# A change to a kernel

A Trainium2 kernel in raw Bass. Each change is traced through the code before it is run; then its result is given, and at the end why.

## The inputs

From the reference program:

~~~python
kernel_name = 'mk_adaln_ffn_d2_seqx_r4_e41d29'
~~~

The reference program's inputs, by name, type and shape:

~~~text
x: float32 [128, 64, 1024]
cond_512: float32 [128, 128]
L0_cond_weights: float32 [4, 64, 64, 3]
L0_cond_biases: float32 [4, 64]
L0_cond_mod_w: float32 [4, 64, 128]
L0_cond_mod_b: float32 [4, 64]
L0_ffn_A: float32 [4, 16, 1024]
L0_ffn_B: float32 [4, 1024, 16]
L0_ffn_Wr: float32 [4, 1024]
L1_cond_weights: float32 [4, 64, 64, 3]
L1_cond_biases: float32 [4, 64]
L1_cond_mod_w: float32 [4, 64, 128]
L1_cond_mod_b: float32 [4, 64]
L1_ffn_base_W: float32 [1024, 1024]
L1_ffn_router_W: float32 [8, 1024]
L1_ffn_lora_A: float32 [8, 1024, 16]
L1_ffn_lora_B: float32 [8, 16, 1024]
~~~

## The kernel

This version passes the check below. Parts that the changes do not touch are left out, as marked.

~~~python
from contextlib import ExitStack
import concourse.bass as bass
from concourse import mybir
F32 = mybir.dt.float32
F32R = mybir.dt.float32r
ALU = mybir.AluOpType
ACT = mybir.ActivationFunctionType
AX_X = mybir.AxisListType.X
P = 128
HALF = 64
PAD_LOGIT = -3.0e38
def build(nc, x, cond_t, conv_t, conv_b, mod_t, mod_b, ffn0_t, lora_b0, ffn1_t, lora_b1, experts, out):
    B, C, L = x.shape
    K = conv_t.shape[3]
    NL = conv_b.shape[2]
    (E0, E1), R = experts, lora_b0.shape[0] // experts[0]
    NPAIR = B // 2
    H = L // 2
    SCALE = 1.0 / float((C * K ** 2) ** 0.5)
    EPS = 1e-8
    N0 = E0 * R
    N1 = E1 * R
    PROJ0 = N0 + E0
    MIDS1 = N1 + E1
    WC = L + MIDS1
    KT = L // P
    IB = KT // 2
# ... lines 28 to 32 left out
    with ExitStack() as ctx:
        def sb(name, shape, dt=F32):
            return ctx.enter_context(nc.sbuf_tensor(name, shape, dt))
        def psum(name, shape):
            return ctx.enter_context(nc.psum_tensor(name, shape, F32))
        def sem(name):
            return ctx.enter_context(nc.semaphore(name))
        def sem_gs(name):
            return [[sem(f"{name}_g{g}_s{s}") for s in range(2)] for g in range(2)]
        def sem_gsl(name, layers):
            return [[[sem(f"{name}_g{g}_s{s}_l{l}") for l in range(layers)] for s in range(2)] for g in range(2)]
        TILES = {0: 0, 1: 2, 3: 6}
        NT = 10
        cw = [sb(f"conv_w_{h}", [P, 2, NT, P], F32R) for h in ("hi", "lo")]
        R2 = sb("layer2_w", [P, 2, 2, P])
        CV = sb("tiles_value", [P, 3 * 2 * P])
        CT = [sb(f"tiles_{h}", [P, 3 * 2 * P], F32R) for h in ("hi", "lo")]
# ... lines 50 to 56 left out
        PS = [sb(f"p_shifted_{h}", [P, 2, H + 2], F32R) for h in ("hi", "lo")]
        P3_ODD = H + 3
        P3 = [sb(f"p3_{h}", [P, 2, 2 * P3_ODD], F32R) for h in ("hi", "lo")]
        V = sb("layer_value", [P, 2, 2, H + 1])
        Y = sb("conv_out", [P, 2, H])
        yT = [sb(f"y_t_{h}", [P, KT, P], F32R) for h in ("hi", "lo")]
        XN = sb("x_rows_sb", [P, L])
        X1 = sb("x1_rows", [P, L])
        NTAB = 10
# ... lines 66 to 72 left out
        G = [sb("gated0_twice", [P, 2, N0]), sb("gated1", [P, 1, N1])]
        GT = [[sb(f"gated{g}_t_{h}", [P, P], F32R) for h in ("hi", "lo")] for g in range(2)]
# ... lines 75 to 81 left out
        gate_e = sb("gate_exp", [P, 2, 8])
# ... lines 83 to 91 left out
        SM_MIDS = (0, 136)
        SM_GT = 0
        SM_END = 416
# ... lines 95 to 117 left out
        value_done = sem_gsl("value_done", 3)
# ... lines 119 to 138 left out
        gated_done = [sem(f"gated_done_g{g}") for g in range(2)]
# ... lines 140 to 153 left out
        FL = 2 * NL
# ... lines 155 to 170 left out
        UP = {(-1, 0): (0, 1, 3), (0, 0): (3, 3, 1), (1, 0): (1, 0, 0),
              (-1, 1): (0, 0, 1), (0, 1): (1, 3, 3), (1, 1): (3, 1, 0)}
        UP_KEYS = list(UP)
        DOWN = {-2: (1, 0, 0), -1: (3, 1, 0), 0: (3, 3, 1), 1: (1, 3, 3), 2: (0, 1, 3), 3: (0, 0, 1)}
        DOWN_KEYS = list(DOWN)
        def fixed_quads():
            a = {(0, 0): None, (1, 0): 0, (0, 1): 0, (1, 1): 1}
            b = {(0, 0): 1, (1, 0): 2, (0, 1): 2, (1, 1): None}
            return [a, b]
        def adjoint_quads():
            res = []
            for top in (-1, 1):
                for j in (-1, 0):
                    res.append({(kh, mh): UP_KEYS.index((top - mh - j, kh)) if abs(top - mh - j) <= 1 else None
                                for kh in range(2) for mh in range(2)})
            return res
        def layer2_quads():
            a = {(0, 0): 0, (1, 0): 1, (0, 1): None, (1, 1): 0}
            b = {(0, 0): 2, (1, 0): None, (0, 1): 1, (1, 1): 2}
            return [a, b]
        def down_quads():
            res = []
            for j in range(4):
                d = {}
                for kh in range(2):
                    for mh in range(2):
                        pos = 2 * (j - 1) + (1 - kh)
                        h = pos - 2 * (1 - mh)
                        d[(kh, mh)] = DOWN_KEYS.index(h) if h in DOWN else None
                res.append(d)
            return res
        def n_of(g, it):
            return it + 1 if g == 0 else it
        def wait(eng, s, count):
            if isinstance(count, int) and count <= 0:
                return
            eng.wait_ge(s, count)
        def groups(it):
            if isinstance(it, int) and it == 0:
                return (0,)
            if isinstance(it, int) and it >= NPAIR:
                return (1,) if it == NPAIR else ()
            return (0, 1)
        def iterations(eng, body):
            body(0)
            body(1)
            with eng.Fori(2, NPAIR - 1) as it:
                body(it)
            body(NPAIR - 1)
            body(NPAIR)
        VALUE_N = (1, 6, 1)
        AFTER_BANK0, AFTER_ENDS = 5, 3
        LO_N = (1, 3)
        GATE_STEPS = (10, 13)
        N_PADS = 16
        def p3_top(h, s):
            return P3[h][0:C, s, 0:2 * (P3_ODD - 1)].rearrange("p (v m) -> p v m", v=2)[:, :, 0:H + 1]
        def p3_bottom(h, s, v):
            a = (P3_ODD, 0)[v]
            return P3[h][C:P, s, a:a + H]
# ... lines 231 to 245 left out
        WIDE = 3 + KT + 2
        EARLY = 8
        block = ctx.enter_context(nc.Block())
        @block.sync
        def _(sp):
# ... lines 251 to 259 left out
            def load_wide(j):
                _, buf, src = wide_part(j, 0)
                if j >= 2:
                    sp.wait_ge(su_wl, j - 1)
                sp.dma_start(buf, src).then_inc(ld_wide[j % 2], 16)
# ... lines 265 to 267 left out
            def load_doubled(it):
                if 0 not in groups(it):
                    return
                for s in range(2):
                    if isinstance(it, int) and it == 1:
                        sp.wait_ge(p0_ready[0][s], 1)
                    else:
                        wait(sp, p0_ready[1][s], it - 1)
                    src = x_rows[bass.ds(it * P + s * C, C), :]
                    sp.dma_start(X2[0:C, s, 1:L + 1], src).then_inc(x2_loaded[s], 16)
                    sp.dma_start(X2[C:P, s, 0:L], src).then_inc(x2_loaded[s], 16)
            def load_rows(it):
                if 0 not in groups(it):
                    return
                wait(sp, x1_kept, it * 32)
                sp.dma_start(XN[:, :], x_rows[bass.ds(it * P, P), :]).then_inc(xn_loaded, 16)
            load_doubled(0)
# ... lines 285 to 288 left out
            def body(it):
                load_doubled(it + 1)
                if 0 in groups(it):
                    if 0 in groups(it + 1):
                        for s in range(2):
                            sp.wait_ge(p0_ready[0][s], it + 2)
                    for b in range(2):
                        sp.wait_ge(x1_done[b], it + 1)
                    for s in range(2):
                        src = XN[s * C:(s + 1) * C, :]
                        sp.dma_start(X2[0:C, s, 1:L + 1], src).then_inc(x1_doubled[s], 16)
                        sp.dma_start(X2[C:P, s, 0:L], src).then_inc(x1_doubled[s], 16)
                if 1 in groups(it):
                    sp.wait_ge(out_done, it)
                    sp.dma_start(out_rows[bass.ds((it - 1) * P, P), :], Yf).then_inc(out_stored, 16)
                if 0 in groups(it):
                    for s in range(2):
                        rows = slice(s * C, (s + 1) * C)
                        sp.dma_start(X1[rows, :], XN[rows, :]).then_inc(x1_kept, 16)
                    for s in range(2):
                        sp.wait_ge(x1_doubled[s], (it + 1) * 32)
                    load_rows(it + 1)
# ... lines 311 to 313 left out
        def _(pool):
            nc.gpsimd.memset(ident[:, :], 0.0).then_inc(pool_step, 1)
            pool.wait_ge(pool_step, 1)
            nc.gpsimd.affine_select(out=ident[:, :], in_=ident[:, :], compare_op=ALU.not_equal, fill=1.0,
                                    base=0, pattern=[[-1, P]], channel_multiplier=1).then_inc(ident_done, 1)
            pads = [(P1[h][:, :, c:c + 1].bitcast(F32), 0.0) for h in range(2) for c in (0, H + 1)]
            pads += [(PS[h][rows, :, c:c + 1].bitcast(F32), 0.0) for h in range(2)
                     for rows, c in ((slice(0, C), H), (slice(C, P), 0))]
            pads += [(P3[h][:, :, c:c + 1].bitcast(F32), 0.0) for h in range(2) for c in (H, P3_ODD - 1)]
            pads += [(top_in[0][:, :], PAD_LOGIT), (top_two[0][:, :], PAD_LOGIT),
                     (top_in[1][:, :], -1.0), (top_two[1][:, :], -1.0)]
            assert len(pads) == N_PADS
            for n, (ap, value) in enumerate(pads):
                nc.gpsimd.memset(ap, value).then_inc(pads_done, 1)
                pool.wait_ge(pads_done, n + 1)
            pool.wait_ge(setup_done, 1)
            for s in range(2):
                nc.gpsimd.memset(X2[0:C, s, 0:1], 0.0).then_inc(pool_step, 1)
                pool.wait_ge(pool_step, 2 + 2 * s)
                nc.gpsimd.memset(X2[C:P, s, L:L + 1], 0.0).then_inc(pool_step, 1)
                pool.wait_ge(pool_step, 3 + 2 * s)
            def split(g, s, n):
                src = X2[:, s, 0:L + 1:2]
                style = pool_stage[:, g, s:s + 1].broadcast_to([P, H + 1])
                hi = P0[g][0][:, s, 0:H + 1]
                nc.gpsimd.tensor_tensor(hi, src, style, ALU.mult).then_inc(p0_part[g][s], 1)
                pool.wait_ge(p0_part[g][s], n * 2 - 1)
                nc.gpsimd.tensor_tensor(src, src, style, ALU.mult).then_inc(p0_part[g][s], 1)
                pool.wait_ge(p0_part[g][s], n * 2)
                nc.gpsimd.tensor_tensor(P0[g][1][:, s, 0:H + 1], src, hi.bitcast(F32), ALU.subtract
                                        ).then_inc(p0_ready[g][s], 1)
            def stage(g, pair, count):
                nc.gpsimd.tensor_copy(pool_stage[:, g, :], tab[:, g, T_S0, bass.ds(pair * 2, 2)]
                                      ).then_inc(pstage_done[g], 1)
                pool.wait_ge(pstage_done[g], count)
            def split0(it):
                stage(0, it, it + 1)
                for s in range(2):
                    pool.wait_ge(x2_loaded[s], (it + 1) * 32)
                    wait(pool, conv_done[0][s][0], it)
                    split(0, s, it + 1)
            def split1(it):
                stage(1, it - 1, it)
                for s in range(2):
                    pool.wait_ge(x1_doubled[s], it * 32)
                    wait(pool, conv_done[1][s][0], it - 1)
                    split(1, s, it)
            split0(0)
            split0(1)
            split1(1)
            with pool.Fori(2, NPAIR) as it:
                split0(it)
                split1(it)
            split1(NPAIR)
        @block.scalar
        def _(act):
            act.wait_ge(su_v, 1)
            nc.scalar.activation(dem, dem, ACT.Sqrt).then_inc(su_q, 1)
            def wide_hi(j):
                dst, src, _ = wide_part(j, 0)
                act.wait_ge(ld_wide[j % 2], 16 * (j // 2 + 1))
                nc.scalar.copy(dst, src).then_inc(su_wh, 1)
            for j in range(EARLY):
                wide_hi(j)
            act.wait_ge(setup_done, 1)
            def stage(g, it):
                if g not in groups(it):
                    return
                pair = it if g == 0 else it - 1
                for s in range(2):
                    wait(act, value_done[g][s][2], n_of(g, it) - 1)
                nc.scalar.copy(act_stage[:, g, :, :], tab[:, g, :, bass.ds(pair * 2, 2)]).then_inc(stage_done[g], 1)
                act.wait_ge(stage_done[g], n_of(g, it))
            def value0(g, s, it):
                if g not in groups(it):
                    return
                act.wait_ge(conv_done[g][s][0], n_of(g, it))
                if g == 1 and 0 in groups(it):
                    act.wait_ge(lo_done[0][s][1], (it + 1) * LO_N[1])
                if g == 0:
                    wait(act, lo_done[1][s][1], (it - 1) * LO_N[1])
                scale, bias = (act_stage[:, g, t, s:s + 1] for t in (T_SC0, T_B0))
                nc.scalar.activation(V[:, s, 0, 0:H], ring[:, s, 0, :], ACT.Identity, bias=bias, scale=scale
                                     ).then_inc(value_done[g][s][0], 1)
            def shift_hi(g, s, it):
                if g not in groups(it):
                    return
                act.wait_ge(hi_done[g][s][0], n_of(g, it))
                nc.scalar.copy(PS[0][0:C, s, 0:H], P1[0][C:P, s, 1:H + 1].bitcast(F32)).then_inc(shifted_hi[g][s], 1)
                nc.scalar.copy(PS[0][C:P, s, 1:H + 1], P1[0][0:C, s, 1:H + 1].bitcast(F32)
                               ).then_inc(shifted_hi[g][s], 1)
            def value12(g, s, it):
                if g not in groups(it):
                    return
                act.wait_ge(conv_done[g][s][1], n_of(g, it))
                def scaled(dst, src, bias, rows):
                    nc.scalar.activation(dst, src, ACT.Identity, bias=act_stage[rows, g, bias, s:s + 1],
                                         scale=act_stage[rows, g, T_SC2, s:s + 1]).then_inc(value_done[g][s][1], 1)
                every, top, bottom = slice(0, P), slice(0, C), slice(C, P)
                scaled(V[:, s, 1, 1:H], ring[:, s, 0, 1:H], T_BI, every)
                scaled(V[bottom, s, 1, 0:1], small[bottom, SM_END:SM_END + 1], T_AB, bottom)
                scaled(V[top, s, 1, H:H + 1], small[top, SM_END + 1:SM_END + 2], T_AB, top)
                scaled(V[:, s, 0, 1:H - 1], ring[:, s, 1, 1:H - 1], T_BI, every)
                scaled(V[:, s, 0, 0:1], ring[:, s, 1, 0:1], T_C0, every)
                scaled(V[:, s, 0, H - 1:H], ring[:, s, 1, H - 1:H], T_C1, every)
            def y2_hi_top(g, s, it):
                if g not in groups(it):
                    return
                act.wait_ge(value_done[g][s][1], n_of(g, it) * VALUE_N[1])
                nc.scalar.copy(p3_top(0, s), V[0:C, s, :, :]).then_inc(hi_done[g][s][1], 1)
            def value3(g, s, it):
                if g not in groups(it):
                    return
                act.wait_ge(conv_done[g][s][2], n_of(g, it))
                if g == 0 or (isinstance(it, int) and it == NPAIR):
                    wait(act, out_stored, (it - 1) * 16)
                nc.scalar.activation(Y[:, s, :], ring[:, s, 1, :], ACT.Identity, bias=bias_nat[:, g, 3:4],
                                     scale=act_stage[:, g, T_SC3, s:s + 1]).then_inc(value_done[g][s][2], 1)
            def r2_hi(g, it):
                if g not in groups(it):
                    return
                act.wait_ge(scaled_done[g], n_of(g, it))
                for s in range(2):
                    if g == 1 and 0 in groups(it):
                        act.wait_ge(conv_done[0][s][1], it + 1)
                    if g == 0:
                        wait(act, conv_done[1][s][1], it - 1)
                nc.scalar.copy(CT[0][:, 0:4 * P], CV[:, 0:4 * P]).then_inc(scaled_hi[g], 1)
            def part_a(g, it):
                if g not in groups(it):
                    return
                act.wait_ge(part_psum[g][0], n_of(g, it))
                nc.scalar.copy(CV[:, 0:4 * P], main[:, 0, :]).then_inc(part_copied[g], 1)
                nc.scalar.copy(CV[:, 4 * P:6 * P].rearrange("p (s n) -> p s n", s=2)[:, :, 0:C],
                               main[:, 0, 0:2 * P].rearrange("p (s n) -> p s n", s=2)[:, :, 0:C]
                               ).then_inc(part_copied[g], 1)
            def tiles_hi(g, it):
                if g not in groups(it):
                    return
                act.wait_ge(tile_summed[g], n_of(g, it) * 2)
                act.wait_ge(part_copied[g], n_of(g, it) * 2)
                nc.scalar.copy(CT[0][:, :], CV[:, :]).then_inc(tile_hi[g], 1)
            def turned_hi(g, s, it):
                if g not in groups(it):
                    return
                act.wait_ge(yt_psum[g][s], n_of(g, it))
                nc.scalar.copy(yT[0][:, :, s * C:(s + 1) * C], tr[:, :, :].rearrange("p b (h c) -> p (b h) c", h=2)
                               ).then_inc(yt_hi[g][s], 1)
            def mids_second(g, it):
                if g not in groups(it):
                    return
                n = (PROJ0, MIDS1)[g]
                act.wait_ge(mids_done[g], n_of(g, it))
                if g == 1 and 0 in groups(it):
                    act.wait_ge(gated_done[0], (it + 1) * 2)
                col = SM_MIDS[g] + n
                nc.scalar.copy(mids_lo[:, 0:n], small[:, col:col + n]).then_inc(mids_lo_copied[g], 1)
            def gate_exp(g, it):
                if g not in groups(it):
                    return
                act.wait_ge(negmax_done[g], n_of(g, it))
                nm, ne = ((N0, E0), (N1, E1))[g]
                nc.scalar.activation(gate_e[:, g, 0:ne], mids[:, nm:nm + ne], ACT.Exp, bias=neg_max[:, g:g + 1]
                                     ).then_inc(exp_done[g], 1)
            def gated_hi(g, it):
                if g not in groups(it):
                    return
                act.wait_ge(gt_psum[g], n_of(g, it))
                nc.scalar.copy(GT[g][0][:, :], small[:, SM_GT:SM_GT + P]).then_inc(gt_hi[g], 1)
            stage(0, 0)
            r2_hi(0, 0)
            part_a(0, 0)
            tiles_hi(0, 0)
            for s in range(2):
                value0(0, s, 0)
                shift_hi(0, s, 0)
            def body(it):
                stage(1, it)
                value12(0, 0, it)
                y2_hi_top(0, 0, it)
                value12(0, 1, it)
                r2_hi(1, it)
                y2_hi_top(0, 1, it)
                value0(1, 0, it)
                value0(1, 1, it)
                shift_hi(1, 0, it)
                value3(0, 0, it)
                part_a(1, it)
                shift_hi(1, 1, it)
                tiles_hi(1, it)
                value3(0, 1, it)
                stage(0, it + 1)
                if isinstance(it, int) and it == 0:
                    for j in range(EARLY, WIDE):
                        wide_hi(j)
                value12(1, 0, it)
                turned_hi(0, 0, it)
                y2_hi_top(1, 0, it)
                value12(1, 1, it)
                r2_hi(0, it + 1)
                turned_hi(0, 1, it)
                y2_hi_top(1, 1, it)
                value3(1, 0, it)
                mids_second(0, it)
                gate_exp(0, it)
                part_a(0, it + 1)
                value3(1, 1, it)
                gated_hi(0, it)
                turned_hi(1, 0, it)
                tiles_hi(0, it + 1)
                value0(0, 0, it + 1)
                turned_hi(1, 1, it)
                shift_hi(0, 0, it + 1)
                value0(0, 1, it + 1)
                shift_hi(0, 1, it + 1)
                mids_second(1, it)
                gate_exp(1, it)
                gated_hi(1, it)
            iterations(act, body)
        @block.vector
        def _(dve):
            chain = [0]
            def link(ins):
                chain[0] += 1
                ins.then_inc(dve_step, 1)
                dve.wait_ge(dve_step, chain[0])
            dve.wait_ge(ld_small, 16 * 9)
            link(nc.vector.tensor_tensor(squares, Vf[:, 0:FL * K * C], Vf[:, 0:FL * K * C], ALU.mult))
            for d in range(2):
                nc.vector.tensor_reduce(w2t[:, :, d, :], squares.rearrange("p (n k c) -> p n c k", n=FL, k=K), AX_X,
                                        ALU.add).then_inc(su_w2, 1)
# ... lines 545 to 577 left out
            def settle(steps):
                chain[0] += steps
                dve.wait_ge(dve_step, chain[0])
            def wide_lo(j):
                dve.wait_ge(su_wh, j + 1)
                hi, src, _ = wide_part(j, 0)
                nc.vector.tensor_tensor(wide_part(j, 1)[0], src, hi.bitcast(F32), ALU.subtract).then_inc(su_wl, 1)
# ... lines 585 to 650 left out
            nc.vector.memset(top_q[:, :], 0.0).then_inc(setup_done, 1)
            def split0(g, s, it):
                if g not in groups(it):
                    return
                n = n_of(g, it)
                value, hi, lo = V[:, s, 0, 0:H], P1[0][:, s, 1:H + 1], P1[1][:, s, 1:H + 1]
                dve.wait_ge(value_done[g][s][0], n)
                nc.vector.tensor_copy(hi, value).then_inc(hi_done[g][s][0], 1)
                dve.wait_ge(hi_done[g][s][0], n)
                nc.vector.tensor_tensor(lo, value, hi.bitcast(F32), ALU.subtract).then_inc(lo_done[g][s][0], 1)
            def shift_lo(g, s, it):
                if g not in groups(it):
                    return
                dve.wait_ge(lo_done[g][s][0], n_of(g, it))
                nc.vector.tensor_copy(PS[1][0:C, s, 0:H], P1[1][C:P, s, 1:H + 1].bitcast(F32)
                                      ).then_inc(shifted_lo[g][s], 1)
                nc.vector.tensor_copy(PS[1][C:P, s, 1:H + 1], P1[1][0:C, s, 1:H + 1].bitcast(F32)
                                      ).then_inc(shifted_lo[g][s], 1)
            def split12(g, s, it):
                if g not in groups(it):
                    return
                n = n_of(g, it)
                dve.wait_ge(value_done[g][s][1], n * VALUE_N[1])
                for v in range(2):
                    nc.vector.tensor_copy(p3_bottom(0, s, v), V[C:P, s, v, 0:H]).then_inc(hi_bottom_done[g][s], 1)
                for v in range(2):
                    dve.wait_ge(hi_bottom_done[g][s], n * 2 - 1 + v)
                    nc.vector.tensor_tensor(p3_bottom(1, s, v), V[C:P, s, v, 0:H], p3_bottom(0, s, v).bitcast(F32),
                                            ALU.subtract).then_inc(lo_done[g][s][1], 1)
                dve.wait_ge(hi_done[g][s][1], n)
                nc.vector.tensor_tensor(p3_top(1, s), V[0:C, s, :, :], p3_top(0, s).bitcast(F32), ALU.subtract
                                        ).then_inc(lo_done[g][s][1], 1)
            def scale_r2(g, it):
                if g not in groups(it):
                    return
                dve.wait_ge(stage_done[g], n_of(g, it))
                if g == 1 and 0 in groups(it):
                    dve.wait_ge(tile_lo[0], it + 1)
                if g == 0:
                    wait(dve, tile_lo[1], it - 1)
                nc.vector.tensor_tensor(CV[:, 0:4 * P].rearrange("p (k s n) -> p k s n", k=2, s=2),
                                        R2[:, g, :, None, :].broadcast_to([P, 2, 2, P]),
                                        act_stage[:, g, T_SC1, None, :, None].broadcast_to([P, 2, 2, P]), ALU.mult
                                        ).then_inc(scaled_done[g], 1)
            def r2_lo(g, it):
                if g not in groups(it):
                    return
                dve.wait_ge(scaled_hi[g], n_of(g, it))
                nc.vector.tensor_tensor(CT[1][:, 0:4 * P], CV[:, 0:4 * P], CT[0][:, 0:4 * P].bitcast(F32),
                                        ALU.subtract).then_inc(scaled_lo[g], 1)
            def sum_tiles(g, it):
                if g not in groups(it):
                    return
                dve.wait_ge(part_psum[g][1], n_of(g, it))
                dve.wait_ge(part_copied[g], n_of(g, it) * 2)
                nc.vector.tensor_tensor(CV[:, 0:4 * P], CV[:, 0:4 * P], main[:, 1, :], ALU.add
                                        ).then_inc(tile_summed[g], 1)
                nc.vector.tensor_copy(CV[:, 4 * P:6 * P].rearrange("p (s n) -> p s n", s=2)[:, :, C:P],
                                      main[:, 1, 2 * P:4 * P].rearrange("p (s n) -> p s n", s=2)[:, :, C:P]
                                      ).then_inc(tile_summed[g], 1)
            def tiles_lo(g, it):
                if g not in groups(it):
                    return
                dve.wait_ge(tile_hi[g], n_of(g, it))
                nc.vector.tensor_tensor(CT[1][:, :], CV[:, :], CT[0][:, :].bitcast(F32), ALU.subtract
                                        ).then_inc(tile_lo[g], 1)
            def turned_lo(g, s, it):
                if g not in groups(it):
                    return
                dve.wait_ge(yt_hi[g][s], n_of(g, it))
                cols = slice(s * C, (s + 1) * C)
                nc.vector.tensor_tensor(yT[1][:, :, cols], tr[:, :, :].rearrange("p b (h c) -> p (b h) c", h=2),
                                        yT[0][:, :, cols].bitcast(F32), ALU.subtract).then_inc(yt_lo[g][s], 1)
            def gating(g, it):
                if g not in groups(it):
                    return
                n = n_of(g, it)
                count = [0]
                def step(ins):
                    count[0] += 1
                    ins.then_inc(gate_step[g], 1)
                    dve.wait_ge(gate_step[g], (n - 1) * GATE_STEPS[g] + count[0])
                def settle():
                    nc.vector.memset(wait_taker[:, :], 0.0)
                dve.wait_ge(mids_lo_copied[g], n)
                col = SM_MIDS[g]
                ne = (E0, E1)[g]
                nm = (N0, N1)[g]
                step(nc.vector.tensor_tensor(mids[:, 0:nm + ne], small[:, col:col + nm + ne], mids_lo[:, 0:nm + ne],
                                             ALU.add))
                logits = mids[:, nm:nm + ne]
                e = gate_e[:, g, 0:ne]
                if g == 0:
                    step(nc.vector.tensor_copy(top_in[0][:, 0:ne], logits))
                    settle()
                    step(nc.vector.max(top_max[:, :], top_in[0][:, :]))
                    nc.vector.tensor_scalar(neg_max[:, 0:1], top_max[:, 0:1], -1.0, None, ALU.mult
                                            ).then_inc(negmax_done[0], 1)
                else:
                    step(nc.vector.tensor_reduce(top_max[:, 0:1], logits, AX_X, ALU.max))
                    nc.vector.tensor_scalar(neg_max[:, 1:2], top_max[:, 0:1], -1.0, None, ALU.mult
                                            ).then_inc(negmax_done[1], 1)
                    dve.wait_ge(exp_done[1], n)
                    step(nc.vector.tensor_reduce(gate_s[:, 1:2], e, AX_X, ALU.add))
                    step(nc.vector.reciprocal(gate_r[:, 1:2], gate_s[:, 1:2]))
                    step(nc.vector.tensor_scalar(top_in[1][:, 0:ne], e, gate_r[:, 1:2], None, ALU.mult))
                    settle()
                    step(nc.vector.max(top_max[:, :], top_in[1][:, :]))
                step(nc.vector.tensor_copy(top_two[g][:, 0:2], top_max[:, 0:2]))
                settle()
                step(nc.vector.match_replace(out=top_q[:, :], in_to_replace=top_two[g][:, :],
                                             in_values=top_in[g][:, :], imm_value=3.0e38))
                step(nc.vector.tensor_tensor(gate_m[:, 0:ne], top_q[:, 0:ne], top_in[g][:, 0:ne], ALU.not_equal))
                if g == 0:
                    dve.wait_ge(exp_done[0], n)
                    step(nc.vector.tensor_tensor(gate[:, 0:ne], gate_m[:, 0:ne], e, ALU.mult))
                else:
                    step(nc.vector.tensor_tensor(gate[:, 0:ne], gate_m[:, 0:ne], top_in[1][:, 0:ne], ALU.mult))
                step(nc.vector.tensor_reduce(gate_s[:, g:g + 1], gate[:, 0:ne], AX_X, ALU.add))
                step(nc.vector.reciprocal(gate_r[:, g:g + 1], gate_s[:, g:g + 1]))
                step(nc.vector.tensor_scalar(gate[:, 0:ne], gate[:, 0:ne], gate_r[:, g:g + 1],
                                             (LORA0_SCALE, LORA1_SCALE)[g], ALU.mult, ALU.mult))
                for d in range(2 - g):
                    nc.vector.tensor_tensor(G[g][:, d, :].rearrange("p (e r) -> p e r", e=ne),
                                            mids[:, 0:nm].rearrange("p (e r) -> p e r", e=ne),
                                            gate[:, 0:ne, None].broadcast_to([P, ne, R]), ALU.mult
                                            ).then_inc(gated_done[g], 1)
                assert count[0] == GATE_STEPS[g]
            def gated_lo(g, it):
                if g not in groups(it):
                    return
                dve.wait_ge(gt_hi[g], n_of(g, it))
                nc.vector.tensor_tensor(GT[g][1][:, :], small[:, SM_GT:SM_GT + P], GT[g][0][:, :].bitcast(F32),
                                        ALU.subtract).then_inc(gt_lo[g], 1)
            def add_out(it):
                if 1 not in groups(it):
                    return
                dve.wait_ge(ffn_done[1], it)
                dve.wait_ge(x1_kept, it * 32)
                nc.vector.tensor_tensor(Y[:, :, :], X1[:, :].rearrange("p (b n) -> p b n", b=2), main[:, :, :],
                                        ALU.add).then_inc(out_done, 1)
            def add_x1(it):
                if 0 not in groups(it):
                    return
                dve.wait_ge(ffn_done[0], it + 1)
                dve.wait_ge(xn_loaded, (it + 1) * 16)
                for b in range(2):
                    cols = slice(b * H, (b + 1) * H)
                    nc.vector.tensor_tensor(XN[:, cols], XN[:, cols], ring[:, b, 1, :], ALU.add
                                            ).then_inc(x1_done[b], 1)
            scale_r2(0, 0)
            r2_lo(0, 0)
            sum_tiles(0, 0)
            tiles_lo(0, 0)
            for s in range(2):
                split0(0, s, 0)
                shift_lo(0, s, 0)
            def body(it):
                scale_r2(1, it)
                split12(0, 0, it)
                r2_lo(1, it)
                split12(0, 1, it)
                split0(1, 0, it)
                split0(1, 1, it)
                shift_lo(1, 0, it)
                sum_tiles(1, it)
                shift_lo(1, 1, it)
                tiles_lo(1, it)
                scale_r2(0, it + 1)
                if isinstance(it, int) and it == 0:
                    for j in range(EARLY, WIDE):
                        wide_lo(j)
                turned_lo(0, 0, it)
                split12(1, 0, it)
                turned_lo(0, 1, it)
                r2_lo(0, it + 1)
                split12(1, 1, it)
                gating(0, it)
                sum_tiles(0, it + 1)
                gated_lo(0, it)
                turned_lo(1, 0, it)
                tiles_lo(0, it + 1)
                split0(0, 0, it + 1)
                turned_lo(1, 1, it)
                shift_lo(0, 0, it + 1)
                add_x1(it)
                split0(0, 1, it + 1)
                shift_lo(0, 1, it + 1)
                gating(1, it)
                gated_lo(1, it)
                add_out(it)
            iterations(dve, body)
        @block.tensor
        def _(pe):
            pe.wait_ge(ld_small, 16 * 9)
            for n in range(FL):
                last = nc.tensor.matmul(s_psum[:, n, :], mw_t[:, n, :, :].rearrange("p d c -> p (d c)"), cond_sb,
                                        start=True, stop=True)
            last.then_inc(su_s, 1)
            pe.wait_ge(su_ss, FL + 1)
            for n in range(FL):
                last = nc.tensor.matmul(d_psum[:, n, :], w2t[0:C, n, :, :].rearrange("p d c -> p (d c)"),
                                        styles_sq[0:C, n, :], start=True, stop=True)
# ... lines 854 to 864 left out
            def product(dst, w, x, first, last):
                nc.tensor.matmul(dst, w[0], x[0], start=first, stop=False)
                nc.tensor.matmul(dst, w[0], x[1], start=False, stop=False)
                return nc.tensor.matmul(dst, w[1], x[0], start=False, stop=last)
            def tile(g, n):
                return [cw[h][:, g, n, :] for h in range(2)]
            def build_tiles(g, it):
                if g not in groups(it):
                    return
                pe.wait_ge(scaled_lo[g], n_of(g, it))
                if g == 1:
                    wait(pe, out_done, it - 1)
                    if 0 in groups(it):
                        pe.wait_ge(tile_summed[0], (it + 1) * 2)
                else:
                    wait(pe, tile_summed[1], (it - 1) * 2)
                for k in range(2):
                    for y in range(2):
                        last = product(main[:, k, y * 2 * P:(y + 1) * 2 * P], tile(g, TILES[1] + 2 * y + k),
                                       [CT[h][:, k * 2 * P:(k + 1) * 2 * P] for h in range(2)], True, True)
                    last.then_inc(part_psum[g][k], 1)
            def chain(dst, g, src, s, parts):
                for m, (t, col) in enumerate(parts):
                    last = product(dst, tile(g, t), [src[h][:, s, col:col + H] for h in range(2)],
                                   m == 0, m == len(parts) - 1)
                return last
            def conv0(g, s, it):
                if g not in groups(it):
                    return
                pe.wait_ge(p0_ready[g][s], n_of(g, it))
                if g == 1 and 0 in groups(it):
                    pe.wait_ge(value_done[0][s][1], (it + 1) * VALUE_N[1] - AFTER_BANK0)
                chain(ring[:, s, 0, :], g, P0[g], s, ((0, 0), (1, 1))).then_inc(conv_done[g][s][0], 1)
            def conv12(g, s, it):
                if g not in groups(it):
                    return
                n = n_of(g, it)
                pe.wait_ge(hi_done[g][s][0], n)
                pe.wait_ge(lo_done[g][s][0], n)
                pe.wait_ge(shifted_hi[g][s], n * 2)
                pe.wait_ge(shifted_lo[g][s], n * 2)
                pe.wait_ge(tile_lo[g], n)
                if g == 0:
                    wait(pe, x1_done[s], it)
                elif 0 in groups(it):
                    pe.wait_ge(value_done[0][s][2], it + 1)
                def sample_tile(y):
                    return [CT[h][:, (2 * y + s) * P:(2 * y + s + 1) * P] for h in range(2)]
                for bank, src in ((0, P1), (1, PS)):
                    for y in range(2):
                        product(ring[:, s, bank, :], sample_tile(y), [src[h][:, s, y:y + H] for h in range(2)],
                                y == 0, y == 1)
                if s == 1:
                    pe.wait_ge(value_done[g][0][1], n * VALUE_N[1] - AFTER_ENDS)
                elif g == 1 and 0 in groups(it):
                    pe.wait_ge(value_done[0][1][1], (it + 1) * VALUE_N[1] - AFTER_ENDS)
                product(small[:, SM_END:SM_END + 2], sample_tile(2), [P1[h][:, s, 1:H + 1:H - 1] for h in range(2)],
                        True, True).then_inc(conv_done[g][s][1], 1)
            def conv3(g, s, it):
                if g not in groups(it):
                    return
                n = n_of(g, it)
                pe.wait_ge(hi_done[g][s][1], n)
                pe.wait_ge(hi_bottom_done[g][s], n * 2)
                pe.wait_ge(lo_done[g][s][1], n * LO_N[1])
                t = TILES[3]
                chain(ring[:, s, 1, :], g, P3, s, ((t, P3_ODD - 1), (t + 1, 0), (t + 2, P3_ODD), (t + 3, 1))
                      ).then_inc(conv_done[g][s][2], 1)
            def turn(g, s, it):
                if g not in groups(it):
                    return
                pe.wait_ge(value_done[g][s][2], n_of(g, it))
                if s == 1:
                    pe.wait_ge(yt_hi[g][0], n_of(g, it))
                    pe.wait_ge(yt_lo[g][0], n_of(g, it))
                for b in range(IB):
                    last = nc.tensor.transpose(tr[:, b, :], Y[:, s, b * P:(b + 1) * P], ident[:, :])
                last.then_inc(yt_psum[g][s], 1)
            def project(g, it):
                if g not in groups(it):
                    return
                for s in range(2):
                    pe.wait_ge(yt_hi[g][s], n_of(g, it))
                    pe.wait_ge(yt_lo[g][s], n_of(g, it))
                if g == 0 and 1 in groups(it):
                    pe.wait_ge(value_done[1][1][1], it * VALUE_N[1] - AFTER_ENDS)
                if g == 1 and isinstance(it, int) and it == 1:
                    pe.wait_ge(su_wl, WIDE)
                n, col = (PROJ0, MIDS1)[g], SM_MIDS[g]
                w = w_mids[g]
                for t in range(KT):
                    both = w[:, t, :, :].rearrange("p h n -> p (h n)")
                    last = nc.tensor.matmul(small[:, col:col + 2 * n], yT[0][:, t, :], both,
                                            start=(t == 0), stop=False)
                    last = nc.tensor.matmul(small[:, col:col + n], yT[1][:, t, :], w[:, t, 0, :],
                                            start=False, stop=(t == KT - 1))
                last.then_inc(mids_done[g], 1)
            def turn_gated(g, it):
                if g not in groups(it):
                    return
                pe.wait_ge(gated_done[g], n_of(g, it) * (2 - g))
                nc.tensor.transpose(small[:, SM_GT:SM_GT + P], G[g][:, :, :].rearrange("p d n -> p (d n)"), ident[:, :]
                                    ).then_inc(gt_psum[g], 1)
            def lora0(n, it):
                if 0 not in groups(it):
                    return
                pe.wait_ge(gt_hi[0], it + 1)
                pe.wait_ge(gt_lo[0], it + 1)
                for h in range(2):
                    last = nc.tensor.matmul(ring[:, n, 1, :], GT[0][h][:, :], b0s[:, n * H:(n + 1) * H],
                                            start=(h == 0), stop=(h == 1))
                if n == 1:
                    last.then_inc(ffn_done[0], 1)
            def base(n, it):
                if 1 not in groups(it):
                    return
                wait(pe, out_done, it - 1)
                pe.wait_ge(tile_summed[1], it * 2)
                if 0 in groups(it + 1):
                    pe.wait_ge(tile_summed[0], (it + 2) * 2)
                for t in range(KT):
                    product(main[:, n, :], [yT[h][:, t, :] for h in range(2)],
                            [w1[h][:, t, n * H:(n + 1) * H] for h in range(2)], t == 0, False)
            def lora1(it):
                if 1 not in groups(it):
                    return
                pe.wait_ge(gt_hi[1], it)
                pe.wait_ge(gt_lo[1], it)
                for n in range(2):
                    last = product(main[:, n, :], [GT[1][h][:, :] for h in range(2)],
                                   [b1s[h][:, n * H:(n + 1) * H] for h in range(2)], False, True)
                last.then_inc(ffn_done[1], 1)
            build_tiles(0, 0)
            conv0(0, 0, 0)
            conv0(0, 1, 0)
            def body(it):
                conv12(0, 0, it)
                conv12(0, 1, it)
                conv0(1, 0, it)
                conv0(1, 1, it)
                conv3(0, 0, it)
                build_tiles(1, it)
                conv3(0, 1, it)
                conv12(1, 0, it)
                turn(0, 0, it)
                conv12(1, 1, it)
                turn(0, 1, it)
                conv3(1, 0, it)
                project(0, it)
                build_tiles(0, it + 1)
                conv3(1, 1, it)
                turn_gated(0, it)
                turn(1, 0, it)
                conv0(0, 0, it + 1)
                turn(1, 1, it)
                lora0(0, it)
                lora0(1, it)
                conv0(0, 1, it + 1)
                project(1, it)
                base(0, it)
                turn_gated(1, it)
                base(1, it)
                lora1(it)
            iterations(pe, body)
_INS = ["x", "cond_t", "conv_t", "conv_b", "mod_t", "mod_b", "ffn0_t", "lora_b0", "ffn1_t", "lora_b1"]
def layouts(x, cond, conv_w, conv_b, mod_w, mod_b, A0, B0, Wr0, base_w, rout_w, A1, B1):
    import numpy as np
    x, cond, A0, B0, Wr0, base_w, rout_w, A1, B1 = (np.asarray(a) for a in (x, cond, A0, B0, Wr0, base_w, rout_w,
                                                                            A1, B1))
    conv_w, conv_b, mod_w, mod_b = (np.stack([np.asarray(a) for a in v]) for v in (conv_w, conv_b, mod_w, mod_b))
    L = x.shape[2]
    def by_position(a):
        return a.reshape(L // 256, 128, 2, -1)[:, :, ::-1].transpose(0, 2, 1, 3).reshape(L // 128, 128, -1)
    return [x, cond.T, conv_w.transpose(3, 0, 1, 4, 2), conv_b.transpose(0, 2, 1),
# ... lines 1039 to 1043 left out
def kernel(x, cond_512, L0_cond_weights, L0_cond_biases, L0_cond_mod_w, L0_cond_mod_b, L0_ffn_A, L0_ffn_B, L0_ffn_Wr,
# ... lines 1045 to 1054 left out
    for name, value in zip(_INS, values):
        a = np.ascontiguousarray(value)
        arrays["in_" + name] = a
        args.append(nc.dram_tensor("in_" + name, a.shape, mybir.dt.from_np(a.dtype), kind="ExternalInput").ap())
    out = nc.dram_tensor("out_x", arrays["in_x"].shape, F32, kind="ExternalOutput").ap()
# ... lines 1060 to 1063 left out
~~~

## The check

Each version is built for the chip and then run in the instruction-level simulator with its race detector on. The run must end, and the outputs must be finite and agree with the reference within bounds. A version can fail by a data race, a semaphore race, a deadlock, NaN or inf, wrong values, a read of memory that it has not written, or a refusal by the build. The simulator fills memory that was never written with NaN and refuses most reads of bytes that still belong to an earlier tile.

## Change 1, to the kernel above

~~~diff
--- before.py
+++ after.py
@@ -487,48 +487,51 @@
             for s in range(2):
                 value0(0, s, 0)
                 shift_hi(0, s, 0)
+            for s in range(2):
+                value12(0, s, 0)
+                y2_hi_top(0, s, 0)
             def body(it):
-                stage(1, it)
-                value12(0, 0, it)
-                y2_hi_top(0, 0, it)
-                value12(0, 1, it)
-                r2_hi(1, it)
-                y2_hi_top(0, 1, it)
                 value0(1, 0, it)
                 value0(1, 1, it)
                 shift_hi(1, 0, it)
-                value3(0, 0, it)
                 part_a(1, it)
                 shift_hi(1, 1, it)
                 tiles_hi(1, it)
+                value3(0, 0, it)
                 value3(0, 1, it)
                 stage(0, it + 1)
                 if isinstance(it, int) and it == 0:
                     for j in range(EARLY, WIDE):
                         wide_hi(j)
+                turned_hi(0, 0, it)
+                turned_hi(0, 1, it)
                 value12(1, 0, it)
-                turned_hi(0, 0, it)
                 y2_hi_top(1, 0, it)
                 value12(1, 1, it)
                 r2_hi(0, it + 1)
-                turned_hi(0, 1, it)
+                mids_second(0, it)
                 y2_hi_top(1, 1, it)
+                value0(0, 0, it + 1)
+                gate_exp(0, it)
                 value3(1, 0, it)
-                mids_second(0, it)
-                gate_exp(0, it)
                 part_a(0, it + 1)
+                shift_hi(0, 0, it + 1)
+                tiles_hi(0, it + 1)
+                gated_hi(0, it)
                 value3(1, 1, it)
-                gated_hi(0, it)
                 turned_hi(1, 0, it)
-                tiles_hi(0, it + 1)
-                value0(0, 0, it + 1)
                 turned_hi(1, 1, it)
-                shift_hi(0, 0, it + 1)
+                stage(1, it + 1)
                 value0(0, 1, it + 1)
                 shift_hi(0, 1, it + 1)
                 mids_second(1, it)
                 gate_exp(1, it)
+                value12(0, 0, it + 1)
+                y2_hi_top(0, 0, it + 1)
+                r2_hi(1, it + 1)
+                value12(0, 1, it + 1)
                 gated_hi(1, it)
+                y2_hi_top(0, 1, it + 1)
             iterations(act, body)
         @block.vector
         def _(dve):
@@ -805,11 +808,9 @@
             for s in range(2):
                 split0(0, s, 0)
                 shift_lo(0, s, 0)
+            for s in range(2):
+                split12(0, s, 0)
             def body(it):
-                scale_r2(1, it)
-                split12(0, 0, it)
-                r2_lo(1, it)
-                split12(0, 1, it)
                 split0(1, 0, it)
                 split0(1, 1, it)
                 shift_lo(1, 0, it)
@@ -821,23 +822,27 @@
                     for j in range(EARLY, WIDE):
                         wide_lo(j)
                 turned_lo(0, 0, it)
+                turned_lo(0, 1, it)
                 split12(1, 0, it)
-                turned_lo(0, 1, it)
                 r2_lo(0, it + 1)
                 split12(1, 1, it)
+                split0(0, 0, it + 1)
                 gating(0, it)
                 sum_tiles(0, it + 1)
+                shift_lo(0, 0, it + 1)
+                tiles_lo(0, it + 1)
                 gated_lo(0, it)
                 turned_lo(1, 0, it)
-                tiles_lo(0, it + 1)
-                split0(0, 0, it + 1)
                 turned_lo(1, 1, it)
-                shift_lo(0, 0, it + 1)
                 add_x1(it)
                 split0(0, 1, it + 1)
                 shift_lo(0, 1, it + 1)
+                scale_r2(1, it + 1)
                 gating(1, it)
+                split12(0, 0, it + 1)
+                r2_lo(1, it + 1)
                 gated_lo(1, it)
+                split12(0, 1, it + 1)
                 add_out(it)
             iterations(dve, body)
         @block.tensor
@@ -894,6 +899,8 @@
                 pe.wait_ge(p0_ready[g][s], n_of(g, it))
                 if g == 1 and 0 in groups(it):
                     pe.wait_ge(value_done[0][s][1], (it + 1) * VALUE_N[1] - AFTER_BANK0)
+                if g == 0:
+                    wait(pe, value_done[1][s][1], (it - 1) * VALUE_N[1] - AFTER_BANK0)
                 chain(ring[:, s, 0, :], g, P0[g], s, ((0, 0), (1, 1))).then_inc(conv_done[g][s][0], 1)
             def conv12(g, s, it):
                 if g not in groups(it):
@@ -914,6 +921,8 @@
                     for y in range(2):
                         product(ring[:, s, bank, :], sample_tile(y), [src[h][:, s, y:y + H] for h in range(2)],
                                 y == 0, y == 1)
+                if g == 0 and s == 0:
+                    wait(pe, gated_done[1], it - 1)
                 if s == 1:
                     pe.wait_ge(value_done[g][0][1], n * VALUE_N[1] - AFTER_ENDS)
                 elif g == 1 and 0 in groups(it):
@@ -963,6 +972,8 @@
                 if g not in groups(it):
                     return
                 pe.wait_ge(gated_done[g], n_of(g, it) * (2 - g))
+                if g == 1 and 0 in groups(it + 1):
+                    pe.wait_ge(value_done[0][1][1], (it + 2) * VALUE_N[1] - AFTER_ENDS)
                 nc.tensor.transpose(small[:, SM_GT:SM_GT + P], G[g][:, :, :].rearrange("p d n -> p (d n)"), ident[:, :]
                                     ).then_inc(gt_psum[g], 1)
             def lora0(n, it):
@@ -975,14 +986,14 @@
                                             start=(h == 0), stop=(h == 1))
                 if n == 1:
                     last.then_inc(ffn_done[0], 1)
-            def base(n, it):
+            def base(n, tiles, it):
                 if 1 not in groups(it):
                     return
                 wait(pe, out_done, it - 1)
                 pe.wait_ge(tile_summed[1], it * 2)
                 if 0 in groups(it + 1):
                     pe.wait_ge(tile_summed[0], (it + 2) * 2)
-                for t in range(KT):
+                for t in tiles:
                     product(main[:, n, :], [yT[h][:, t, :] for h in range(2)],
                             [w1[h][:, t, n * H:(n + 1) * H] for h in range(2)], t == 0, False)
             def lora1(it):
@@ -997,33 +1008,36 @@
             build_tiles(0, 0)
             conv0(0, 0, 0)
             conv0(0, 1, 0)
+            conv12(0, 0, 0)
+            conv12(0, 1, 0)
             def body(it):
-                conv12(0, 0, it)
-                conv12(0, 1, it)
                 conv0(1, 0, it)
                 conv0(1, 1, it)
+                build_tiles(1, it)
                 conv3(0, 0, it)
-                build_tiles(1, it)
                 conv3(0, 1, it)
+                turn(0, 0, it)
                 conv12(1, 0, it)
-                turn(0, 0, it)
+                turn(0, 1, it)
                 conv12(1, 1, it)
-                turn(0, 1, it)
+                project(0, it)
+                conv0(0, 0, it + 1)
                 conv3(1, 0, it)
-                project(0, it)
                 build_tiles(0, it + 1)
                 conv3(1, 1, it)
                 turn_gated(0, it)
                 turn(1, 0, it)
-                conv0(0, 0, it + 1)
-                turn(1, 1, it)
                 lora0(0, it)
                 lora0(1, it)
+                turn(1, 1, it)
                 conv0(0, 1, it + 1)
                 project(1, it)
-                base(0, it)
+                base(0, range(KT), it)
+                conv12(0, 0, it + 1)
+                conv12(0, 1, it + 1)
+                base(1, range(KT // 2), it)
                 turn_gated(1, it)
-                base(1, it)
+                base(1, range(KT // 2, KT), it)
                 lora1(it)
             iterations(pe, body)
 _INS = ["x", "cond_t", "conv_t", "conv_b", "mod_t", "mod_b", "ffn0_t", "lora_b0", "ffn1_t", "lora_b1"]
~~~

### Trace

1. Hunks in order.
 - ACT: `value12`/`y2_hi_top` for pair 0 move to the prologue, and the body is rotated. `value12(0,·,it+1)`, `stage(1, it+1)` and `r2_hi(1, it+1)` come at the end. `value0(0,0,it+1)` is earlier. `gated_hi(0, it)` now precedes `value3(1, 1, it)`. Buffers: V, P1/PS/P3, CT, yT, ring, small.
 - DVE: the same rotation of `split12`, `scale_r2`, `r2_lo`, `split0`, `tiles_lo`.
 - PE `conv0`: g=0 gains a wait on `value_done[1][s][1]`.
 - PE `conv12`: g=0, s=0 gains a wait on `gated_done[1]` before `small`.
 - PE `turn_gated`: g=1 gains a wait on `value_done[0][1][1]`.
 - PE `base`: takes a range of tiles.
 - PE body: rotated. `lora0(0)` and `lora0(1)` now stand before `turn(1, 1, it)`.

2. Trip indices. Body(0): `groups(0)` is (0,), so the removed `stage(1,0)`, `scale_r2(1,0)` and `r2_hi(1,0)` were empty. The end of body(0) issues them for it+1=1. Body(NPAIR-1) issues group 1 for NPAIR and skips group 0. Body(NPAIR) passes NPAIR+1, where `groups` gives (). No pair is lost or done twice.

3. `conv0(0,s,it+1)` overwrites `ring[:, s, 0, :]`, which `conv12(1,s,it)` filled. Its new wait is ((it+1)-1)*6-5: skipped for pairs 0 and 1, then 1 for pair 2 and 7 for pair 3. That is the first `scaled` of group 1 at n=it, the only `value12` reader of bank 0. Closed.

4. Can V be overwritten by the earlier `value0(0,0,it+1)`? It waits `lo_done[1][s][1]` ≥ it*3, which covers all of `split12(1,0,it)`, and that in turn waited for `hi_done[1][0][1]`. For P1, `split0(0,0,it+1)` needs `value0`, which needs `conv0(0,0,it+1)`. That stands behind `conv12(1,0,it)` and `conv12(1,1,it)` on PE, and by the Trainium skill's TensorE page matmuls complete in program order. Closed.

5. P3: `y2_hi_top(1,s)` and `split12(1,s)` need `conv_done[1][s][1]`, issued after both `conv3(0,·,it)`. For group 0 of it+1, `conv12(0,·,it+1)` follows both `conv3(1,·,it)`. Closed.

6. `small`. `conv12(0,0,it+1)` writes columns 416:418 in the bank that `gating(1,it)` reads. The new wait is `gated_done[1]` ≥ it, and gating(1) increments it once per trip, after its read of `small`. Then `turn_gated(1,it)` waits (it+2)*6-3, meaning three `scaled` of `value12(0,1,it+1)`, which include both SM_END readers. At it=NPAIR-1 that wait is left out, as no `conv12(0,·,NPAIR)` exists. Closed.

7. Does the rotation make a cycle? PE `conv12(0,0,it+1)` needs `gating(1,it)`, which needs `mids_second(1,it)` and `gate_exp(1,it)`. On ACT both stand before `value12(0,0,it+1)`, and on DVE gating(1) stands before `split12(0,0,it+1)`. `r2_hi(1,it+1)` needs `conv_done[0][1][1]`; that `conv12(0,1)` needs 3 of `value12(0,0,it+1)`, earlier on ACT. `turn_gated(1)` needs `value12(0,1,it+1)`, earlier on ACT than `gated_hi(1)`. `split0(0,0,it+1)` before gating(0) needs `value0(0,0,it+1)`, which stands before `gate_exp(0)` on ACT. No cycle.

8. `base(1, ...)` in two halves: only t==0 has start, and the intervening transpose writes `small`, not `main`. The order t=0..KT-1 is kept. Closed.

9. `lora0(n,it)` writes `ring[:, n, 1, :]`. The previous contents for n=1 are the output of `conv3(1,1,it)`, read by ACT in `value3(1,1,it)`: `nc.scalar.activation(Y[:, s, :], ring[:, s, 1, :], ...)`. What orders the read before the write?
 - Before the change, `turn(1, 1, it)` stood ahead of `lora0` and waits `value_done[1][1][2]`. ACT also ran `value3(1,1,it)` ahead of `gated_hi(0,it)`.
 - After it, PE runs `conv3(1,1)`, `turn_gated(0)`, `turn(1,0)`, `lora0(0)`, `lora0(1)`, `turn(1,1)`. `turn(1,0,it)` waits only `value_done[1][0][2]`, that is s=0.
 - `lora0` waits `gt_hi[0]` ≥ it+1 and `gt_lo[0]` ≥ it+1. `gt_hi[0]` comes from `gated_hi(0,it)`, now directly before `value3(1,1,it)` on ACT. `gt_lo[0]` comes from DVE `gated_lo(0,it)`, which waits only `gt_hi[0]`; earlier DVE work in this body (`tiles_lo(0,it+1)`, `shift_lo(0,0,it+1)`) depends on ACT work also ahead of `gated_hi`.

10. Real numbers, it=1: `gt_hi[0]` and `gt_lo[0]` reach 2 while `value_done[1][1][2]` may still be 0. PE passes both waits in `lora0`, issues two matmuls for n=0 and then the n=1 matmul with start into ring[1,1]. ACT has only just begun `value3(1,1,1)`, or has not begun it. No semaphore joins them. Group 0's n=0 half is safe, since `turn(1,0,1)` waited for `value3(1,0,1)`. The trip it=0 has no group 1 and is clean. All of it=1..NPAIR-1 are exposed.

11. Could another wait close it? `add_x1` and the later `turn(1,1)` come after the write. `conv12` waits on `value_done` for group 0 only. `stage(1,it+1)` is after on ACT. None that precedes `lora0(1,it)` counts `value3(1,1,it)`. The Trainium skill's PSUM page says a TensorE write and a ScalarE read in one bank and quadrant at once are a collision, with no stall by the hardware.

12. Remaining: `conv12(0,s,it+1)` overwrites ring[s,1] after `x1_done[s]` ≥ it+1, so after `add_x1(it)` has read it. For yT, `turn(1,0)` follows `project(0)` on PE, and `turn(0,0,it+1)` follows `base`. CT: `r2_hi` waits both `conv_done` values of the other group. These close.

13. Forecast: the unordered pair is PE's `lora0(1,it)` write and ACT's `value3(1,1,it)` read of ring[:,1,1,:], first at it=1. It is absent from the ordering on every schedule, and steps 2 to 8 show no earlier deadlock. Wrong values could follow from the same overwrite, but the race detector meets the pair first.

Verdict before the run: it fails with a data race (chance of passing: 4 in 100).

### Result

The version failed with a data race.

~~~text
PsumBankConflict: PSUM bank conflict (core 0): PE WRITE(psum_conv) and the earlier Activation READ(psum_conv) both use PSUM bank 3, partitions 0-31, and nothing orders them: the earlier instruction is Activation instruction #113 and engine PE is only synchronized with Activation instructions through #112.
Prior Instruction I-582 : ACT Activation wait:S[conv_done_g1_s1_l2]>=1 out=[dt.float32@conv_out_set+512:[[1024, 128], [1, 512]]] in=[dt.float32@psum_conv_set+1536:[[2048, 128], [1, 512]], dt.float32@conv_bias_set+7:[[8, 128], [1, 1]], dt.float32@act_stage_set+31:[[40, 128], [1, 1]], 0] func=ActivationFunctionType.Identity  update:S[value_done_g1_s1_l2]++1
Current Instruction I-2287 :  PE Matmult wait:S[gt_lo_g0]>=2 out=[dt.float32@psum_conv_set+1536:[[2048, 128], [1, 512]]] in=[dt.float32r@lora_b0_hi_over_lo_set+512:[[1024, 128], [1, 512]], dt.float32r@gated0_t_hi_set:[[128, 128], [1, 128]]] start_tensor_calc=True stop_tensor_calc=False tile_size=(128, 128) tile_position=(0, 0) 
~~~

## Trying a fix

Step 9 found this, with numbers in step 10. I-582 is ACT's `value3(1, 1, 1)` reading bank 3, `ring[:, 1, 1, :]`; I-2287 is PE's `lora0(1, 1)`, waiting only for `gt_lo_g0` ≥ 2. The repair must count that read before writing; a wait in `lora0` keeps the rotation.

~~~diff
--- before.py
+++ after.py
@@ -982,4 +982,6 @@
                 pe.wait_ge(gt_hi[0], it + 1)
                 pe.wait_ge(gt_lo[0], it + 1)
+                if 1 in groups(it):
+                    pe.wait_ge(value_done[1][n][2], it)
                 for h in range(2):
                     last = nc.tensor.matmul(ring[:, n, 1, :], GT[0][h][:, :], b0s[:, n * H:(n + 1) * H],
~~~

`value3(1, n, it)` brings its semaphore to `it`, so each `lora0` half now follows the last read of its bank. Its `conv3(1, n, it)` stands earlier on PE, and ACT needs only `gated_hi(0, it)` before it, so no cycle forms. Trip 0 has no group 1 and skips the wait. The risk left is another pair hidden behind this one; the other rotated buffers, recounted, show none. Chance of passing: 91 in 100.

The patched version passed the check.

The pass confirms that the counted read closes the pair and leaves no cycle in simulation; the patched version was not run on a chip. It cures the fault and gives up only the unsafe overlap. For n=0 the wait is redundant after `turn(1, 0, it)`.

"waiting only for `gt_lo_g0` ≥ 2" omits `gt_hi[0]`. "ACT needs only `gated_hi(0, it)` before it" is false: `value3` also waits for `conv_done[1][n][2]`, and for n=0 `value3(1, 0, it)` stands before `gated_hi(0, it)` on ACT. Neither point makes a cycle, since `conv3(1, n, it)` and `turn_gated(0, it)` both stand before `lora0` on PE.

## Why change 1 failed

In the kernel before the change, the wait of `turn(1, 1, it)` on `value_done[1][1][2]` held PE until the read was done, and ACT ran `value3(1, 1, it)` before `gated_hi(0, it)`.

The Trainium skill's PSUM page requires an order between two engines on one bank and quadrant. On a chip an overlap raises an error and spoils the read, and an earlier write replaces the data; whether a given run overlaps was not tested.

The trace in hindsight. Steps 9 and 10 decided it, with the right pair and first trip.

Step 11 is false in "`conv12` waits on `value_done` for group 0 only": with g=1 and s=1 it waits for `value_done[1][0][1]` to reach n*6-3. That is layer 1 of sample 0, so the missing order stands.

The patched version's pass agrees with the closings in steps 2 to 8 and 12 as far as the simulator goes. The trace named no second fault.

To carry over. When a step that carries a wait is moved behind a write on the same engine, check whether that wait also protected what the write overwrites, which in PSUM means its whole bank and quadrants. Check too whether the engine whose signal the writer still awaits now gives it before its own read of that memory.
